# A change to a kernel

A Trainium2 kernel in Tile for eight cores. Each change is traced through the code before it is run; then its result is given, and at the end why.

## The kernel

This version passes the check below.

~~~python
import numpy as np
import ml_dtypes
from concourse import mybir
import concourse.bass as bass
from concourse.libnrt import PhysicalAddress
from concourse.replica_groups import get_dma_mask_from_physical, logical_to_physical_core_id
A = mybir.AluOpType
AF = mybir.ActivationFunctionType
AX = mybir.AxisListType
BF = mybir.dt.bfloat16
F16 = mybir.dt.float16
F32 = mybir.dt.float32
G8 = [list(range(8))]
BIG = 1.0e30
BIGK = 30000.0
N = 513
W = 128
LNSET = "natural_log_exp_and_others"
def input_shard_spec():
    return {"L0_attn_x": ("core_a", ("core_b", "hbm"), None)}
def _core_table():
    t = np.zeros((8, 128, 48), np.float32)
    for r in range(8):
        c = r % 4
        t[r, :, 44] = BIGK if c == 0 else 0.0
        t[r, :, 0] = 0.0 if c == 0 else 1.0
        for q in range(8):
            valid = (q // 4 == r // 4) and (q < r)
            t[r, :, 2 + q] = 0.0 if valid else BIG
            t[r, :, 10 + q] = -512.0 * (r - q) if valid else 0.0
            t[r, :, 18 + q] = 1.0 if valid else 0.0
            t[r, :, 26 + q] = 0.0 if valid else 1.0
            t[r, :, 34 + q] = 1.0 if q < r else 0.0
        if c:
            t[r, 2 * (r - 1), 42] = 1.0
            t[r, 2 * (r - 1) + 1, 43] = 1.0
    return t
def _mats():
    m = np.zeros((128, 5, 128), np.float32)
    m[:, 0] = np.eye(128)
    m[:, 1] = np.eye(128) - 1.0 / 128
    m[:, 2] = 1.0 / 128
    m[:, 3] = np.triu(np.ones((128, 128)), 1)
    m[:, 4] = 1.0
    return m.astype(ml_dtypes.bfloat16)
def _eye16():
    return np.stack([np.eye(128), np.ones((128, 128))], axis=1).astype(np.float16)
def _base():
    m = np.zeros((8, 64), np.float32)
    for e in range(8):
        m[:, e::8] = 512.0 * e - 2048.0
    return m.astype(ml_dtypes.bfloat16)
def _erows():
    m = np.zeros((8, 8, 128), np.float32)
    for e in range(8):
        m[e, e] = 1.0
    return m.astype(ml_dtypes.bfloat16)
VA = ["ln1_g", "ln1_b", "mix_k", "time_decay"]
VM = ["mix_v", "mix_r"]
VB = ["time_first", "ln2_g", "ln2_b", "cmix_k", "cmix_r"]
def kernel(tc, ins, outs):
    with tc.sbuf_pool(name="sb", bufs=1) as sb, tc.psum_pool(name="ps", bufs=1) as pp:
        _kernel(tc, ins, outs, sb, pp)
def _kernel(tc, ins, outs, sb, pp):
    nc = tc.nc
    V, S, P, T = nc.vector, nc.scalar, nc.gpsimd, nc.tensor
    out = outs[0]
    x0 = ins["L0_attn_x"][:, :, :].rearrange("b t c -> (b t) c")
    of = out[:, :, :].rearrange("b t c -> (b t) c")
    ctab_d = nc.inline_tensor(_core_table(), name="core_table")
    mats_d = nc.inline_tensor(_mats(), name="mats")
    eye16_d = nc.inline_tensor(_eye16(), name="eye16")
    erow_d = nc.inline_tensor(_erows(), name="erow")
    base_d = nc.inline_tensor(_base(), name="base")
    L = lambda n: ins["L0_attn_" + n]
    Fi = lambda n: ins["L0_ffn_" + n]
    def vecrow(n):
        s = L(n)
        return s[:, :, :].rearrange("a b c -> (a b) c") if len(s.shape) == 3 else s[:].rearrange("(a c) -> a c", a=1)
    def st(name, cols, dt=F32, parts=128):
        return sb.tile([parts] + (cols if isinstance(cols, list) else [cols]), dt, name=name)
    def pt(name, cols, bank, dt=F32):
        return pp.tile([128] + (cols if isinstance(cols, list) else [cols]), dt, name=name, offset=bank * 2048)
    HA, HB = (0, 257), (257, N)
    HALVES = (HA, HB)
    ex0 = st("ex0", 128, BF, parts=16)
    ex1 = st("ex1", [8, 2]); ex2 = st("ex2", [8, 2]); ex3 = st("ex3", [8, 8])
    every = [st(f"every{i}", [8, 256], BF) for i in range(2)]
    E = mybir.EngineType
    with tc.manual_schedule(engines={E.PE, E.Activation, E.DVE, E.Pool, E.SP}), \
            tc.collective(replica_groups=G8, shared_outs=[ex0[:], ex1[:], ex2[:], ex3[:], every[0][:], every[1][:]], sems=6) as cc:
        sem0, sem1, sem2, sem3, sem4, sem5 = cc.sems
        xl = st("xl", 128, BF, parts=2); x = st("x", [4, 128], BF); mats = st("mats", [5, 128], BF)
        va_ = st("va_", 128, BF, parts=8); vm_ = st("vm_", 128, BF, parts=8); vb_ = st("vb_", 128, BF, parts=8); wk = st("wk", [3, 128], BF)
        ident, cent, onesm, ltri, ones = (mats[:, i, :] for i in range(5))
        wz = st("wz", 512, BF)
        V.memset(va_[:], 0.0); V.memset(wz[:], 0.0); V.memset(vm_[:], 0.0); V.memset(vb_[:], 0.0)
        S.dma_start(out=xl[:], in_=x0[510:512, :])
        nc.sync.dma_start(out=x[:], in_=x0.rearrange("(p j) c -> p j c", j=4))
        S.dma_start(out=mats[:], in_=mats_d[:, :, :])
        for i, n in enumerate(VA):
            nc.sync.dma_start(out=va_[i:i + 1, :], in_=vecrow(n))
        S.dma_start(out=wk[:, 0, :], in_=L("w_tk")[:, :])
        S.preload_act_table_set(LNSET)
        ct = st("ct", 48)
        pid = P.partition_id()
        P.dma_start(out=ct[:], in_=ctab_d[bass.ds(pid, 1), :, :].rearrange("o p k -> p (o k)"))
        inc = cc.remote_dma_broadcast_einops(ex0[:], xl[:], remote_sem=sem0, repeat="R p f -> S (R p) f")
        cc.wait_inc(sem0, inc, acquire=[ex0[:]])
        ld = nc.sync.dma_start
        for i, n in enumerate(VM):
            ld(out=vm_[i:i + 1, :], in_=vecrow(n))
        ld(out=wk[:, 1, :], in_=L("w_tv")[:, :])
        ld(out=wk[:, 2, :], in_=L("w_tr")[:, :])
        for i, n in enumerate(VB):
            ld(out=vb_[i:i + 1, :], in_=vecrow(n))
        wg = st("wg", 8, BF); ld(out=wg[:], in_=Fi("wg")[:, :])
        wcr = st("wcr", 128, BF); ld(out=wcr[:], in_=L("w_cr")[:, :])
        wck = st("wck", 512, BF); ld(out=wck[:], in_=L("w_ck")[:, :])
        wcv = st("wcv", [4, 128], BF); ld(out=wcv[:], in_=L("w_cv")[:, :].rearrange("(p f) c -> p f c", f=4))
        base = st("base", 32, BF); P.memset(base[:], 0.0); ld(out=base[0:1, :], in_=base_d[0:1, 0:32])
        eye16 = st("eye16", [2, 128], F16); ld(out=eye16[:], in_=eye16_d[:, :, :])
        erow = st("erow", [8, 128], BF); P.memset(erow[:], 0.0); ld(out=erow[0:8, :, :], in_=erow_d[:, :, :])
        b1r = st("b1r", 512, BF); P.memset(b1r[:], 0.0); ld(out=b1r[0:8, :], in_=Fi("b1")[:, :])
        b2b = st("b2b", [8, 128], BF); ld(out=b2b[:], in_=Fi("b2")[:, :].rearrange("(o e) m -> o e m", o=1).broadcast_to([128, 8, 128]))
        w1 = st("w1", [8, 512], BF); w2 = st("w2", [8, 4, 128], BF)
        def load_experts(e):
            ld(out=w1[:, e:e + 4, :], in_=Fi("w1")[e:e + 4, :, :].rearrange("e m f -> m e f"))
            ld(out=w2[:, e:e + 4, :, :], in_=Fi("w2")[e:e + 4, :, :].rearrange("e (p f) m -> p e f m", f=4))
        wu = pt("wu", 512, 7)
        def warm(ap, n=1):
            for _ in range(n):
                T.matmul(wu[:, 0:ap.shape[1]], wz[:, 0:128], ap, start=True, stop=True)
        warm(wz[:], 9)
        epsc = st("epsc", 1); V.memset(epsc[:], 1e-5)
        c40 = st("c40", 1); V.memset(c40[:], 40.0)
        ms = st("ms", N); V.memset(ms[:, 0:1], BIGK)
        Pt = st("Pt", N, BF); V.memset(Pt[:, 0:1], 0.0)
        Aa = st("Aa", N, BF); V.memset(Aa[:, 0:1], 0.0)
        Cp = st("Cp", N, BF); V.memset(Cp[:, 0:1], 1.0)
        bs = st("bs", [5, 6]); mv = st("mv", [5, 2])
        V.memset(mv[:, 4, :], 0.0)
        for j in range(4):
            V.bn_stats(bs[:, j, :], x[:, j, :])
        for j in range(4):
            V.bn_aggr(mv[:, j, :], bs[:, j, :])
        V.bn_stats(bs[0:16, 4, :], ex0[:])
        V.bn_aggr(mv[0:16, 4, :], bs[0:16, 4, :])
        rs = st("rs", 5); nm = st("nm", 5)
        S.activation(rs[:], mv[:, :, 1], AF.Ln, bias=epsc[:])
        S.activation(rs[:], rs[:], AF.Exp, scale=-0.5)
        V.scalar_tensor_tensor(nm[:], mv[:, :, 0], -1.0, rs[:], op0=A.mult, op1=A.mult)
        xn = st("xn", [4, 128], BF); xnh = st("xnh", 128, BF, parts=16)
        for j in (0, 1):
            V.tensor_scalar(xn[:, j, :], x[:, j, :], rs[:, j:j + 1], nm[:, j:j + 1], op0=A.mult, op1=A.add)
        S.activation(xn[:, 2, :], x[:, 2, :], AF.Identity, bias=nm[:, 2:3], scale=rs[:, 2:3])
        P.tensor_scalar(xn[:, 3, :], x[:, 3, :], rs[:, 3:4], nm[:, 3:4], op0=A.mult, op1=A.add)
        pxt = pt("pxt", 512, 3, BF)
        for j in range(4):
            T.transpose(pxt[:, j * 128:(j + 1) * 128], x[:, j, :], ident)
        xT = st("xT", N, BF)
        ramp = st("ramp", N)
        P.iota(ramp[:], [[1, N]], base=0, channel_multiplier=0, allow_small_or_imprecise_dtypes=True)
        pva = pt("pva", 24, 2, BF)
        T.transpose(pva[:, 0:8], va_[:], ident[0:8, 0:8])
        vt = st("vt", 8); om = st("om", 3); vn = st("vn", 2); ctb = st("ctb", 3, BF); gm = st("gm", 2)
        V.tensor_copy(vt[:], pva[:, 0:8])
        V.tensor_scalar(om[:, 0:1], vt[:, 2:3], -1.0, 1.0, op0=A.mult, op1=A.add)
        col = {n: vt[:, i:i + 1] for i, n in enumerate(VA)}
        ph = [pt(f"ph{i}", [2, 128], i, BF) for i in range(2)]
        for j in range(4):
            T.transpose(ph[j // 2][:, j % 2, :], xn[:, j, :], ident)
        wmix = st("wmix", [8, 128], BF)
        def premix(eng, i, m, o):
            sg_, op = (-1.0, A.mult) if i == 0 else (None, A.bypass)
            eng.tensor_scalar(wmix[:, 2 * i, :], wk[:, i, :], m, sg_, op0=A.mult, op1=op)
            eng.tensor_scalar(wmix[:, 2 * i + 1, :], wk[:, i, :], o, sg_, op0=A.mult, op1=op)
        premix(V, 0, vt[:, 2:3], om[:, 0:1])
        V.tensor_scalar(xnh[:], ex0[:], rs[0:16, 4:5], nm[0:16, 4:5], op0=A.mult, op1=A.add)
        V.tensor_copy(ctb[:], ct[:, 42:45])
        V.tensor_scalar(gm[:], vt[:, 0:2], ct[:, 0:1], None, op0=A.mult)
        hT = st("hT", 514, BF)
        hv = hT[:, 2:514].rearrange("c (p j) -> c p j", j=4)
        V.tensor_scalar(hv[:, :, 0:2], ph[0][:].rearrange("c j p -> c p j"), col["ln1_g"], col["ln1_b"], op0=A.mult, op1=A.add)
        S.activation(hv[:, :, 2:4], ph[1][:].rearrange("c j p -> c p j"), AF.Identity, bias=col["ln1_b"], scale=col["ln1_g"])
        hal = pt("hal", 8, 4)
        T.matmul(hal[:, 0:2], xnh[:], ctb[0:16, 0:2], start=True, stop=True)
        T.matmul(hal[:, 2:4], ex0[:], ctb[0:16, 0:2], start=True, stop=True)
        V.tensor_scalar(hT[:, 0:2], hal[:, 0:2], gm[:, 0:1], gm[:, 1:2], op0=A.mult, op1=A.add)
        def proj(i, name, bank):
            ps = pt(name, 1024, bank)
            for lo, hi in ((0, 512), (512, 513)):
                T.matmul(ps[:, lo:hi], wmix[:, 2 * i, :], hT[:, lo + 1:hi + 1], start=True, stop=False)
                T.matmul(ps[:, lo:hi], wmix[:, 2 * i + 1, :], hT[:, lo:hi], start=False, stop=(i > 0 or lo > 0))
                if i == 0 and lo == 0:
                    T.matmul(ps[:, 0:1], ident, ctb[:, 2:3], start=False, stop=True)
            return ps
        T.transpose(pva[:, 16:24], vm_[:], ident[0:8, 0:8])
        kp = proj(0, "kp", 5)
        wramp = st("wramp", N); noff = st("noff", 8)
        V.tensor_scalar(wramp[:], ramp[:], col["time_decay"], None, op0=A.mult)
        V.tensor_scalar(noff[:], ct[:, 10:18], col["time_decay"], None, op0=A.mult)
        V.tensor_tensor(noff[:], noff[:], ct[:, 2:10], op=A.add)
        V.tensor_copy(vn[:], pva[:, 16:18])
        V.tensor_scalar(om[:, 1:3], vn[:], -1.0, 1.0, op0=A.mult, op1=A.add)
        premix(P, 2, vn[:, 1:2], om[:, 2:3])
        premix(V, 1, vn[:, 0:1], om[:, 1:2])
        S.activation(xT[:, 1:513].rearrange("c (p j) -> c p j", j=4), pxt[:].rearrange("c (j p) -> c p j", j=4), AF.Copy)
        V.tensor_copy(xT[:, 0:1], hal[:, 3:4])
        vp = proj(1, "vp", 0)
        rp = proj(2, "rp", 3)
        T.transpose(pva[:, 8:16], vb_[:], ident[0:8, 0:8])
        s1 = st("s1", 2); kwn = st("kwn", N)
        V.tensor_tensor_reduce(kwn[:, 0:512], kp[:, 0:512], wramp[:, 0:512], 1.0, BIG, A.add, A.min, accum_out=s1[:, 0:1])
        V.tensor_tensor(kwn[:, 512:513], kp[:, 512:513], wramp[:, 512:513], op=A.add)
        junk = st("junk", 512, BF)
        S.activation(junk[:], kwn[:, 0:512], AF.Exp, bias=s1[:, 0:1], scale=-1.0, accum_out=s1[:, 1:2])
        inc = cc.remote_dma_broadcast_einops(ex1[:], s1[:], remote_sem=sem1, repeat="R p f -> S p R f")
        cc.wait_inc(sem1, inc, acquire=[ex1[:]])
        d = st("d", N, F16); dp = st("dp", N, F16); dc = st("dc", N, F16)
        Ed = st("Ed", N, BF); bb = st("bb", N, BF); a_ = st("a_", N, BF); X = st("X", N, BF)
        wdec = col["time_decay"]
        def scan_ms(lo, hi):
            hi = min(hi, 512)
            V.tensor_tensor_scan(ms[:, lo + 1:hi + 1], kp[:, lo:hi], wdec.broadcast_to([128, hi - lo]),
                                 BIGK if lo == 0 else ms[:, lo:lo + 1], op0=A.min, op1=A.subtract)
        def diff(lo, hi):
            V.tensor_tensor(d[:, lo:hi], kp[:, lo:hi], ms[:, lo:hi], op=A.subtract)
            V.tensor_scalar(dp[:, lo:hi], d[:, lo:hi], 0.0, None, op0=A.max)
            V.tensor_scalar(dc[:, lo:hi], d[:, lo:hi], 40.0, None, op0=A.min)
            S.activation(bb[:, lo:hi], dp[:, lo:hi], AF.Exp, scale=-1.0)
            S.activation(Ed[:, lo:hi], dc[:, lo:hi], AF.Exp)
        def scan_pt(lo, hi):
            h2_ = min(hi, 512)
            V.tensor_scalar(a_[:, lo:hi], Ed[:, lo:hi], 1.0, None, op0=A.min)
            V.tensor_tensor_scan(Pt[:, lo + 1:h2_ + 1], a_[:, lo:h2_], bb[:, lo:h2_], 0.0 if lo == 0 else Pt[:, lo:lo + 1], op0=A.mult, op1=A.add)
        r_t = st("r_t", N); r = st("r", N, BF); vv = st("vv", N, BF)
        e1 = st("e1", 8); nmin = st("nmin", 1); e2 = st("e2", 8); pin = st("pin", 1); lin = st("lin", 1); e2s = st("e2s", 8)
        vu = st("vu", 8); eu = st("eu", 1)
        wgp = pt("wgp", 16, 2)
        wgf = st("wgf", 8); rl_ = st("rl_", [3, 16], BF)
        X1 = st("X1", N, BF); e1u = st("e1u", N, BF); t1 = st("t1", N, BF); e2v = st("e2v", N, BF)
        lx = st("lx", N); e2u = st("e2u", N, BF); lg = st("lg", N); g = st("g", N, BF)
        kwc = st("kwc", N); Ein = st("Ein", N, BF)
        CL = 1.0e18
        s2 = st("s2", 2)
        def scan_cp(lo, hi):
            hi = min(hi, 512)
            V.tensor_tensor_scan(Cp[:, lo + 1:hi + 1], e1u[:, lo:hi], e1u[:, lo:hi], 1.0 if lo == 0 else Cp[:, lo:lo + 1], op0=A.mult, op1=A.bypass)
        def scan_aa(lo, hi):
            hi = min(hi, 512)
            V.tensor_tensor(e2v[:, lo:hi], e2u[:, lo:hi], vv[:, lo:hi], op=A.mult)
            V.tensor_tensor_scan(Aa[:, lo + 1:hi + 1], e1u[:, lo:hi], e2v[:, lo:hi], 0.0 if lo == 0 else Aa[:, lo:lo + 1], op0=A.mult, op1=A.add)
        def make_x(lo, hi):
            V.tensor_tensor(X[:, lo:hi], Ein[:, lo:hi], X[:, lo:hi], op=A.add)
            V.tensor_scalar(X1[:, lo:hi], X[:, lo:hi], 1.0, CL, op0=A.max, op1=A.min)
            S.activation(lx[:, lo:hi], X1[:, lo:hi], AF.Ln)
            S.activation(e2u[:, lo:hi], lx[:, lo:hi], AF.Exp, scale=-1.0)
            V.tensor_scalar(e1u[:, lo:hi], X[:, lo:hi], 1.0, None, op0=A.min)
        def mul_x(lo, hi):
            V.tensor_tensor(X[:, lo:hi], Ed[:, lo:hi], Pt[:, lo:hi], op=A.mult)
        S.activation(vv[:], vp[:, 0:N], AF.Copy)
        scan_ms(*HA)
        T.matmul(wgp[:, 0:8], cent, wg[:], start=True, stop=True)
        diff(*HA)
        V.tensor_copy(vu[:], pva[:, 8:16])
        for i, n in enumerate(VB):
            col[n] = vu[:, i:i + 1]
        V.tensor_scalar(eu[:], col["time_first"], 80.0, -80.0, op0=A.min, op1=A.max)
        S.activation(eu[:], eu[:], AF.Exp, scale=-1.0)
        S.activation(r_t[:], rp[:, 0:N], AF.Relu, bias=c40[:])
        warm(bb[:, 0:257], 3)
        scan_ms(*HB)
        V.tensor_tensor(e1[:], ex1[:, :, 0], noff[:], op=A.add)
        V.tensor_tensor(d[:, HB[0]:N], kp[:, HB[0]:N], ms[:, HB[0]:N], op=A.subtract)
        V.tensor_reduce(nmin[:], e1[:], axis=AX.X, op=A.min)
        S.activation(e2[:], e1[:], AF.Exp, bias=nmin[:], scale=-1.0)
        V.memset(w1[0:1, 0, 0:1], 0.0)
        load_experts(0)
        load_experts(4)
        V.tensor_scalar(dp[:, HB[0]:N], d[:, HB[0]:N], 0.0, None, op0=A.max)
        V.tensor_scalar(dc[:, HB[0]:N], d[:, HB[0]:N], 40.0, None, op0=A.min)
        S.activation(bb[:, HB[0]:N], dp[:, HB[0]:N], AF.Exp, scale=-1.0)
        V.tensor_tensor_reduce(e2s[:], e2[:], ex1[:, :, 1], 1.0, 0.0, A.mult, A.add, accum_out=pin[:])
        S.activation(lin[:], pin[:], AF.Ln)
        S.activation(Ed[:, HB[0]:N], dc[:, HB[0]:N], AF.Exp)
        S.activation(wgf[:], wgp[:, 0:8], AF.Copy)
        warm(Ed[:, 0:257], 3); warm(bb[:, 257:N], 3)
        mg = st("mg", 4)
        P.tensor_tensor(mg[:, 0:1], col["cmix_r"], col["ln2_g"], op=A.mult)
        P.tensor_tensor(mg[:, 1:2], col["ln2_g"], mg[:, 0:1], op=A.subtract)
        P.tensor_tensor(mg[:, 2:3], col["cmix_k"], col["ln2_g"], op=A.mult)
        P.tensor_tensor(mg[:, 3:4], col["ln2_g"], mg[:, 2:3], op=A.subtract)
        bc = st("bc", [3], F32); bcb = st("bcb", 4, BF); nf = st("nf", 1)
        P.tensor_scalar(nf[:], ct[:, 0:1], -1.0, None, op0=A.add)
        P.tensor_scalar(bc[:, 0:1], col["cmix_k"], -1.0, 1.0, op0=A.mult, op1=A.add)
        P.tensor_scalar(bc[:, 1:2], col["cmix_r"], -1.0, 1.0, op0=A.mult, op1=A.add)
        P.tensor_scalar(bc[:, 0:2], bc[:, 0:2], col["ln2_b"], nf[:], op0=A.mult, op1=A.mult)
        P.tensor_copy(bcb[:, 0:1], col["ln2_b"])
        P.tensor_copy(bcb[:, 1:3], bc[:, 0:2])
        wcm = st("wcm", [2, 512], BF)
        for f in range(4):
            T.matmul(wgp[:, 8 + f:9 + f], wck[:, f::4], bcb[:, 0:1], start=True, stop=True)
        T.matmul(wgp[:, 12:13], wcr[:], bcb[:, 0:1], start=True, stop=True)
        fb = st("fb", 5); crb = st("crb", 1)
        P.tensor_scalar(wcm[:, 0, :], wck[:], mg[:, 2:3], None, op0=A.mult)
        P.tensor_scalar(wcm[:, 1, :], wck[:], mg[:, 3:4], None, op0=A.mult)
        P.tensor_scalar(wmix[:, 6, :], wcr[:], mg[:, 0:1], None, op0=A.mult)
        P.tensor_scalar(wmix[:, 7, :], wcr[:], mg[:, 1:2], None, op0=A.mult)
        P.tensor_copy(rl_[:, 0, 0:8], wgf[:])
        P.tensor_tensor(rl_[:, 0, 8:16], wgf[:], rl_[:, 0, 0:8], op=A.subtract)
        P.tensor_scalar(rl_[:, 1, :], rl_[:, 0, :], 2.0, None, op0=A.mult)
        cent2 = st("cent2", 128, BF)
        P.tensor_scalar(cent2[:], cent, 2.0, None, op0=A.mult)
        V.tensor_scalar(a_[:, 0:257], Ed[:, 0:257], 1.0, None, op0=A.min)
        V.scalar_tensor_tensor(lin[:], nmin[:], 40.0, lin[:], op0=A.add, op1=A.subtract)
        V.tensor_tensor_scan(Pt[:, 1:258], a_[:, 0:257], bb[:, 0:257], 0.0, op0=A.mult, op1=A.add)
        for lo, hi in HALVES:
            S.activation(kwc[:, lo:hi], kwn[:, lo:hi], AF.Relu, bias=lin[:], scale=-1.0)
            S.activation(Ein[:, lo:hi], kwc[:, lo:hi], AF.Exp, bias=c40[:], scale=-1.0)
        warm(Ed[:, 257:N], 4); warm(Ein[:, 0:257], 4); warm(vv[:, 0:512], 2)
        mul_x(*HA)
        scan_pt(*HB)
        make_x(*HA)
        mul_x(*HB)
        make_x(*HB)
        S.activation(r_t[:], r_t[:], AF.Exp, bias=c40[:], scale=-1.0)
        S.activation(r_t[:], r_t[:], AF.Ln, bias=1.0)
        warm(e1u[:, 0:257], 4); warm(e2u[:, 0:257], 4)
        scan_cp(*HA)
        scan_aa(*HA)
        V.tensor_scalar(t1[:], X[:], eu[:], CL, op0=A.mult, op1=A.min)
        S.activation(lg[:], t1[:], AF.Ln, bias=1.0)
        S.activation(g[:], lg[:], AF.Exp, scale=-1.0)
        S.activation(r[:], r_t[:], AF.Exp, scale=-1.0)
        scan_cp(*HB)
        scan_aa(*HB)
        V.tensor_copy(s2[:, 0:1], Cp[:, 512:513])
        warm(e2u[:, 257:N], 4); warm(e2v[:, 257:512], 5)
        V.tensor_copy(s2[:, 1:2], Aa[:, 512:513])
        warm(Aa[:, 0:512], 3)
        inc = cc.remote_dma_broadcast_einops(ex2[:], s2[:], remote_sem=sem2, repeat="R p f -> S p R f")
        cc.wait_inc(sem2, inc, acquire=[ex2[:]])
        rg = st("rg", N, BF); hg = st("hg", N, BF); rgv = st("rgv", N, BF); hA = st("hA", N, BF); hC = st("hC", N, BF)
        V.tensor_tensor(rg[:], r[:], g[:], op=A.mult)
        V.tensor_tensor(hg[:], r[:], rg[:], op=A.subtract)
        V.tensor_tensor(hA[:], hg[:], Aa[:, 0:N], op=A.mult)
        P.tensor_tensor(rgv[:], rg[:], vv[:], op=A.mult)
        A8 = st("A8", 8); B8 = st("B8", 8); sc8 = st("sc8", 8)
        V.tensor_tensor(A8[:], ex2[:, :, 0], ct[:, 18:26], op=A.mult)
        V.tensor_tensor(B8[:], ex2[:, :, 1], ct[:, 18:26], op=A.mult)
        V.tensor_tensor(A8[:], A8[:], ct[:, 26:34], op=A.add)
        V.tensor_tensor_scan(sc8[:], A8[:], B8[:], 0.0, op0=A.mult, op1=A.add)
        centa = st("centa", 128, BF)
        V.tensor_scalar(centa[:], cent, sc8[:, 7:8], None, op0=A.mult)
        for lo, hi in HALVES:
            V.tensor_tensor(hC[:, lo:hi], hg[:, lo:hi], Cp[:, lo:hi], op=A.mult)
        V.tensor_copy(fb[:], wgp[:, 8:13])
        V.tensor_scalar(crb[:], fb[:, 4:5], 40.0, None, op0=A.add)
        P.tensor_scalar(rl_[:, 2, :], rl_[:, 0, :], sc8[:, 7:8], None, op0=A.mult)
        zt = pt("zt", [4, 128], 3); zl = pt("zl", [4, 8], 4)
        ckv = st("ckv", 512, BF)
        zterms = [(xT, cent2[:], 1, 1), (rgv, cent, 0, 1), (hA, cent, 0, 1), (hC, centa[:], 2, 1), (ckv, cent, 0, 0)]
        def zmm(i):
            t, m, w, o = zterms[i]
            for j in range(4):
                lh = t[:, o + j:o + 512:4]
                T.matmul(zl[:, j, :], lh, rl_[:, w, 0:8], start=(i == 0 and j == 0), stop=False)
                T.matmul(zl[:, j, :], lh, rl_[:, w, 8:16], start=False, stop=(i == 4 and j == 3))
                if i < 4:
                    T.matmul(zt[:, j, :], lh, m, start=(i == 0 and j == 0), stop=False)
            if i == 4:
                for j in range(4):
                    T.matmul(zt[:, j, :], t[:, o + j:o + 512:4], m, start=False, stop=(j == 3))
        zmm(0)
        xc = [pt(f"xc{i}", 512, 5 + i) for i in range(2)]
        terms = [(cent, xT), (cent, hA), (cent, rgv), (centa[:], hC)]
        for i, (m, t) in enumerate(terms):
            for q, (lo, hi) in enumerate(HALVES):
                T.matmul(xc[q][:, 0:hi - lo], m, t[:, lo:hi], start=(i == 0), stop=(i == 3))
        vr = [pt(f"vr{i}", 512, i) for i in range(2)]
        sq = st("sq", N, BF); r2 = st("r2", N); h2 = st("h2", N, BF)
        for q, (lo, hi) in enumerate(HALVES):
            S.activation(sq[:, lo:hi], xc[q][:, 0:hi - lo], AF.Square)
            T.matmul(vr[q][:, 0:hi - lo], onesm, sq[:, lo:hi], start=True, stop=True)
        zmm(1); zmm(2); zmm(3)
        warm(sq[:, 0:512], 2)
        for q, (lo, hi) in enumerate(HALVES):
            S.activation(r2[:, lo:hi], vr[q][:, 0:hi - lo], AF.Ln, bias=epsc[:])
            S.activation(r2[:, lo:hi], r2[:, lo:hi], AF.Exp, scale=-0.5)
            V.tensor_tensor(h2[:, lo:hi], xc[q][:, 0:hi - lo], r2[:, lo:hi], op=A.mult)
        kk = [st(f"kk{q}", [4, 256], BF) for q in range(2)]
        rl = [st(f"rl{q}", [4, 256], BF) for q in range(2)]
        ckb = ((2, 0), (7, 5))
        ck = [[pt(f"ck{q}{i}", [2, 256], ckb[q][i]) for i in range(2)] for q in range(2)]
        crp = pt("crp", [2, 256], 1)
        kvp = pt("kvp", [2, 256], 6)
        cr = st("cr", 512, BF); crt = st("crt", 512)
        def ckmm(q, f):
            c = ck[q][f // 2][:, f % 2, :]
            lo = 256 * q
            first, last = f % 2 == 0, f % 2 == 1
            T.matmul(c, wcm[:, 0, f::4], h2[:, lo + 1:lo + 257], start=first, stop=False)
            T.matmul(c, wcm[:, 1, f::4], h2[:, lo:lo + 256], start=False, stop=(q == 1 and last))
            if q == 0:
                T.matmul(c[:, 0:1], wck[:, f::4], bcb[:, 1:2], start=False, stop=last)
        def crmm(q):
            lo = 256 * q
            T.matmul(crp[:, q, :], wmix[:, 6, :], h2[:, lo + 1:lo + 257], start=True, stop=False)
            T.matmul(crp[:, q, :], wmix[:, 7, :], h2[:, lo:lo + 256], start=False, stop=(q == 1))
            if q == 0:
                T.matmul(crp[:, 0, 0:1], wcr[:], bcb[:, 2:3], start=False, stop=True)
        for q in range(2):
            sl = slice(256 * q, 256 * q + 256)
            crmm(q)
            for f in range(4):
                ckmm(q, f)
            V.tensor_scalar(crt[:, sl], crp[:, q, :], fb[:, 4:5], -40.0, op0=A.add, op1=A.max)
            for f in (0, 1):
                S.activation(rl[q][:, f, :], ck[q][0][:, f, :], AF.Relu, bias=fb[:, f:f + 1])
            for f in (2, 3):
                V.tensor_scalar(rl[q][:, f, :], ck[q][1][:, f - 2, :], fb[:, f:f + 1], 0.0, op0=A.add, op1=A.max)
            S.activation(crt[:, sl], crt[:, sl], AF.Exp, scale=-1.0)
            S.activation(crt[:, sl], crt[:, sl], AF.Ln, bias=1.0)
            S.activation(cr[:, sl], crt[:, sl], AF.Exp, scale=-1.0)
            if q == 0:
                P.tensor_tensor(kk[q][:, 0:2, :], rl[q][:, 0:2, :], rl[q][:, 0:2, :], op=A.mult)
            else:
                V.tensor_tensor(kk[q][:, 0:2, :], rl[q][:, 0:2, :], rl[q][:, 0:2, :], op=A.mult)
            V.tensor_tensor(kk[q][:, 2:4, :], rl[q][:, 2:4, :], rl[q][:, 2:4, :], op=A.mult)
        wu2 = pt("wu2", 512, 0)
        def warm2(ap, n=1):
            for _ in range(n):
                T.matmul(wu2[:, 0:ap.shape[1]], wz[:, 0:128], ap, start=True, stop=True)
        warm2(rl[1][:, 0:2, :].rearrange("p f c -> p (f c)"), 2)
        for q in range(2):
            for f in range(4):
                T.matmul(kvp[:, q, :], wcv[:, f, :], kk[q][:, f, :], start=(f == 0), stop=(f == 3))
            if q == 0:
                warm2(rl[1][:, 2:4, :].rearrange("p f c -> p (f c)"), 2)
        warm2(kk[1][:, 2:4, :].rearrange("p f c -> p (f c)"), 3)
        for q in range(2):
            V.tensor_tensor(ckv[:, 256 * q:256 * q + 256], cr[:, 256 * q:256 * q + 256], kvp[:, q, :], op=A.mult)
        zmm(4)
        warm2(ckv[:, 0:512], 4)
        zb = st("zb", [4, 128], BF); zs = st("zs", 128); va4 = st("va4", 4); rs4 = st("rs4", 4)
        for j in range(4):
            S.activation(zs[:], zt[:, j, :], AF.Square, accum_out=va4[:, j:j + 1])
        S.activation(rs4[:], va4[:], AF.Ln, bias=epsc[:], scale=1.0 / 128)
        S.activation(rs4[:], rs4[:], AF.Exp, scale=-0.5)
        for j in range(4):
            S.activation(zb[:, j, :], zt[:, j, :], AF.Copy, scale=rs4[:, j:j + 1])
        mx = st("mx", 4); sh = st("sh", [4, 8]); oh0 = st("oh0", [4, 8]); oh = st("oh", [4, 8], BF); rev = st("rev", [4, 8]); mx2 = st("mx2", 4)
        bc8 = lambda t: t[:].unsqueeze(2).broadcast_to([128, 4, 8])
        P.iota(rev[:], [[0, 4], [-1, 8]], base=8, channel_multiplier=0, allow_small_or_imprecise_dtypes=True)
        iof = st("iof", [8, 128], F16)
        P.iota(iof[:], [[512, 8], [1, 128]], base=-2048, channel_multiplier=0, allow_small_or_imprecise_dtypes=True)
        iop = st("iop", 8)
        P.iota(iop[:], [[512, 8]], base=-2048, channel_multiplier=1, allow_small_or_imprecise_dtypes=True)
        iob = st("iob", 8)
        P.iota(iob[:], [[512, 8]], base=-2048, channel_multiplier=0, allow_small_or_imprecise_dtypes=True)
        V.tensor_reduce(mx[:], zl[:], axis=AX.X, op=A.max)
        V.tensor_tensor(oh0[:], zl[:], bc8(mx), op=A.is_ge)
        V.tensor_tensor(oh0[:], oh0[:], rev[:], op=A.mult)
        V.tensor_reduce(mx2[:], oh0[:], axis=AX.X, op=A.max)
        V.tensor_tensor(oh[:], rev[:], bc8(mx2), op=A.is_equal)
        V.tensor_tensor(sh[:], zl[:], bc8(mx), op=A.subtract)
        cnp = pt("cnp", [5, 8], 7)
        warm2(ckv[:, 0:512], 1)
        T.matmul(cnp[:, 0:4, :], ones, base[:], start=True, stop=False)
        for j in range(4):
            T.matmul(cnp[:, 0:4, :], ltri, oh[:, j:j + 1, :].broadcast_to([128, 4, 8]), start=False, stop=False)
        for j in range(3):
            T.matmul(cnp[:, j + 1:4, :], ident, oh[:, j:j + 1, :].broadcast_to([128, 3 - j, 8]), start=False, stop=False)
        for j in range(4):
            T.matmul(cnp[:, 4, :], ones, oh[:, j, :], start=False, stop=(j == 3))
        warm2(oh[:].rearrange("p j e -> p (j e)"), 1)
        warm2(ckv[:, 0:512], 2)
        pm = st("pm", [4, 8]); slot = st("slot", 4); cnt = st("cnt", 8)
        V.tensor_tensor(pm[:], cnp[:, 0:4, :], oh[:], op=A.mult)
        V.tensor_reduce(slot[:], pm[:], axis=AX.X, op=A.add)
        dg = st("dg", [4, 128], F16); srow = st("srow", 512, F16)
        for j in range(4):
            P.tensor_scalar(dg[:, j, :], eye16[:, 0, :], slot[:, j:j + 1], None, op0=A.mult)
        Pm = st("Pm", [4, 8, 128], BF); xs = st("xs", [8, 128], BF)
        xsp = [pt(f"xsp{i}", [2, 128], b) for i, b in enumerate((1, 5, 6, 0))]
        def onehot(lo, hi):
            for j in range(4):
                V.tensor_scalar(Pm[:, j, lo:hi, :], iof[:, lo:hi, :], slot[:, j:j + 1], None, op0=A.is_equal)
        def gather(i):
            for j in range(4):
                T.matmul(xsp[i][:], zb[:, j, :], Pm[:, j, 2 * i:2 * i + 2, :], start=(j == 0), stop=(j == 3))
        eg = st("eg", [4, 8]); sg = st("sg", 4); gate = st("gate", 4)
        V.tensor_tensor(sh[:], sh[:], bc8(rs4), op=A.mult)
        onehot(0, 2)
        V.tensor_copy(cnt[:], cnp[:, 4, :])
        gather(0)
        S.activation(eg[:], sh[:], AF.Exp)
        S.preload_act_table_set("gelu_apprx_tanh_and_others")
        onehot(2, 4)
        V.tensor_copy(xs[:, 0:2, :], xsp[0][:])
        gather(1)
        onehot(4, 8)
        V.tensor_copy(xs[:, 2:4, :], xsp[1][:])
        inc = cc.remote_dma_broadcast_einops(ex3[:], cnt[:], remote_sem=sem3, repeat="R p f -> S p R f")
        cc.wait_inc(sem3, inc, acquire=[ex3[:]])
        srp = pt("srp", 512, 2)
        acc = pt("acc", [4, 128], 2)
        PmT = st("PmT", [8, 512], BF)
        x4 = st("x4", [4, 128])
        ys = st("ys", [8, 128], BF); h = st("h", [8, 4, 128], BF)
        hp = [pt(f"hp{e}", [4, 128], (4, 7, 1)[e % 3]) for e in range(8)]
        yp = [pt(f"yp{e}", 128, (5, 6, 0)[e % 3]) for e in range(8)]
        def up(e):
            for f in range(4):
                T.matmul(hp[e][:, f, :], b1r[:, f::4], erow[:, e, :], start=(f == 0), stop=False)
            for f in range(4):
                T.matmul(hp[e][:, f, :], w1[:, e, f::4], xs[:, e, :], start=False, stop=(f == 3))
            S.activation(h[:, e], hp[e][:], AF.Gelu_apprx_tanh)
        def down(e):
            for f in range(4):
                T.matmul(yp[e][:], h[:, e, f, :], w2[:, e, f, :], start=(f == 0), stop=(f == 3))
            V.tensor_tensor(ys[:, e, :], yp[e][:], b2b[:, e, :], op=A.add)
        def comb(e):
            for j in range(4):
                T.matmul(acc[:, j, :], PmT[:, e, j * 128:(j + 1) * 128], ys[:, e, :], start=(e == 0 and j == 0), stop=(e == 7 and j == 3))
        def pmt(e):
            V.tensor_scalar(PmT[:, e, :], srow[:], iop[:, e:e + 1], None, op0=A.is_equal)
        up(0)
        T.matmul(srp[:], eye16[:, 1, :], dg[:].rearrange("p j t -> p (j t)"), start=True, stop=True)
        gather(2)
        S.activation(xs[:, 4:6, :], xsp[2][:], AF.Copy)
        S.activation(srow[:], srp[:], AF.Copy)
        up(1)
        gather(3)
        S.activation(xs[:, 6:8, :], xsp[3][:], AF.Copy)
        up(2)
        down(0)
        pmt(0); pmt(1)
        up(3)
        down(1)
        pmt(2)
        for j in range(2):
            S.activation(x4[:, j, :], zt[:, j, :], AF.Copy, scale=rs4[:, j:j + 1])
        comb(0)
        up(4)
        down(2)
        pmt(3)
        comb(1)
        up(5)
        for j in range(2, 4):
            S.activation(x4[:, j, :], zt[:, j, :], AF.Copy, scale=rs4[:, j:j + 1])
        down(3)
        pmt(4)
        comb(2)
        up(6)
        down(4)
        pmt(5); pmt(6); pmt(7)
        comb(3)
        up(7)
        down(5)
        pmr = st("pmr", [8, 8]); pre = st("pre", 8); gk = st("gk", 4)
        V.tensor_reduce(sg[:], eg[:], axis=AX.X, op=A.add)
        V.reciprocal(gate[:], sg[:])
        top = st("top", 1, mybir.dt.int32, parts=1)
        V.tensor_reduce(top[:], cnt[0:1, :], axis=AX.X, op=A.max)
        V.tensor_tensor(pmr[:], ex3[:], ct[:, 34:42].unsqueeze(2).broadcast_to([128, 8, 8]), op=A.mult)
        V.tensor_reduce(pre[:], pmr[:].rearrange("p r e -> p e r"), axis=AX.X, op=A.add)
        V.tensor_tensor(pre[:], pre[:], iob[:], op=A.subtract)
        V.tensor_tensor(pm[:], oh[:], pre[:].unsqueeze(1).broadcast_to([128, 4, 8]), op=A.mult)
        comb(4)
        down(6)
        V.tensor_reduce(gk[:], pm[:], axis=AX.X, op=A.add)
        V.tensor_tensor(gk[:], gk[:], slot[:], op=A.add)
        V.tensor_scalar(gk[:], gk[:], 512.0, None, op0=A.is_lt)
        V.tensor_tensor(gk[:], gk[:], gate[:], op=A.mult)
        comb(5)
        down(7)
        comb(6)
        comb(7)
        novf = nc.values_load(top[0:1, 0:1], engines=[E.PE, E.Activation, E.DVE], min_val=0, max_val=512)
        with tc.If(novf > W):
            bse = st("bse", 4); okm = st("okm", 4); mk = st("mk", [4, 8]); xo = st("xo", 512, BF); ho = st("ho", [4, 512], BF)
            V.tensor_tensor(pm[:], oh[:], iob[:].unsqueeze(1).broadcast_to([128, 4, 8]), op=A.mult)
            V.tensor_reduce(bse[:], pm[:], axis=AX.X, op=A.add)
            V.tensor_tensor(okm[:], slot[:], bse[:], op=A.subtract)
            V.scalar_tensor_tensor(okm[:], okm[:], float(W), gk[:], op0=A.is_ge, op1=A.mult)
            V.tensor_tensor(mk[:], oh[:], bc8(okm), op=A.mult)
            xop = pt("xop", 512, 4, BF)
            for j in range(4):
                T.transpose(xop[:, j * 128:(j + 1) * 128], zb[:, j, :], ident)
            V.tensor_copy(xo[:], xop[:])
            for e in range(8):
                for f in range(4):
                    ph2 = pt(f"ph2_{e}_{f}", 512, (7, 1)[f % 2])
                    T.matmul(ph2[:], w1[:, e, f::4], xo[:], start=True, stop=False)
                    T.matmul(ph2[:], b1r[:, f::4], erow[:, e, 0:1].broadcast_to([128, 512]), start=False, stop=True)
                    S.activation(ho[:, f, :], ph2[:], AF.Gelu_apprx_tanh)
                for j in range(4):
                    py2 = pt(f"py2_{e}_{j}", 128, (5, 6)[j % 2])
                    T.matmul(py2[:], onesm, b2b[:, e, :], start=True, stop=False)
                    for f in range(4):
                        T.matmul(py2[:], ho[:, f, j * 128:(j + 1) * 128], w2[:, e, f, :], start=False, stop=(f == 3))
                    V.scalar_tensor_tensor(x4[:, j, :], py2[:], mk[:, j, e:e + 1], x4[:, j, :], op0=A.mult, op1=A.add)
        S.preload_act_table_set(LNSET)
        o = st("o", [4, 128]); bs5 = st("bs5", [4, 6]); mv5 = st("mv5", [4, 2]); rs5 = st("rs5", 4); nm5 = st("nm5", 4)
        o5 = [st(f"o5{i}", [2, 128], BF) for i in range(2)]
        def stats(i):
            for j in (2 * i, 2 * i + 1):
                V.scalar_tensor_tensor(o[:, j, :], acc[:, j, :], gk[:, j:j + 1], x4[:, j, :], op0=A.mult, op1=A.add)
            for j in (2 * i, 2 * i + 1):
                V.bn_stats(bs5[:, j, :], o[:, j, :])
            for j in (2 * i, 2 * i + 1):
                V.bn_aggr(mv5[:, j, :], bs5[:, j, :])
            sl = slice(2 * i, 2 * i + 2)
            S.activation(rs5[:, sl], mv5[:, sl, 1], AF.Ln, bias=epsc[:])
            S.activation(rs5[:, sl], rs5[:, sl], AF.Exp, scale=-0.5)
        def shift(i):
            sl = slice(2 * i, 2 * i + 2)
            V.scalar_tensor_tensor(nm5[:, sl], mv5[:, sl, 0], -1.0, rs5[:, sl], op0=A.mult, op1=A.mult)
        def scaled(eng, j):
            dst = o5[j // 2][:, j % 2, :]
            if eng is S:
                S.activation(dst, o[:, j, :], AF.Identity, bias=nm5[:, j:j + 1], scale=rs5[:, j:j + 1])
            else:
                V.tensor_scalar(dst, o[:, j, :], rs5[:, j:j + 1], nm5[:, j:j + 1], op0=A.mult, op1=A.add)
        stats(0)
        for j in (2, 3):
            V.scalar_tensor_tensor(o[:, j, :], acc[:, j, :], gk[:, j:j + 1], x4[:, j, :], op0=A.mult, op1=A.add)
        shift(0)
        scaled(S, 0)
        for j in (2, 3):
            V.bn_stats(bs5[:, j, :], o[:, j, :])
        scaled(V, 1)
        for j in (2, 3):
            V.bn_aggr(mv5[:, j, :], bs5[:, j, :])
        S.activation(rs5[:, 2:4], mv5[:, 2:4, 1], AF.Ln, bias=epsc[:])
        S.activation(rs5[:, 2:4], rs5[:, 2:4], AF.Exp, scale=-0.5)
        shift(1)
        scaled(V, 2)
        scaled(S, 3)
        flat = lambda i: o5[i][:].rearrange("p j c -> p (j c)")
        ov_ = of.rearrange("(r p i j) c -> i p r (j c)", p=128, r=8, i=2)
        for arm in tc.SwitchCoreId([E.Pool, E.SP, E.Activation], n=128):
            me = arm.logical % 8
            to = PhysicalAddress.from_phys(logical_to_physical_core_id(arm.logical - me, 0))
            if me:
                for i, sem in ((0, sem4), (1, sem5)):
                    cc.remote_dma(every[i][:, me, :], flat(i), remote_sem=sem, pid=to.pnc, routing_id=to.rid,
                                  dma_engine_mask=get_dma_mask_from_physical(arm.pa.phys, to.phys))
            else:
                total = sum(bin(get_dma_mask_from_physical(logical_to_physical_core_id(arm.logical + r, 0), to.phys)).count("1") for r in range(1, 8))
                for i, eng, sem in ((0, nc.sync, sem4), (1, S, sem5)):
                    cc.wait_inc(sem, total, acquire=[every[i][:]])
                    eng.dma_start(out=ov_[i][:, 0, :], in_=flat(i))
                    eng.dma_start(out=ov_[i][:, 1:8, :], in_=every[i][:, 1:8, :])
~~~

## The check

Each version is built for the chip and then run in the instruction-level simulator with its race detector on. The run must end, and the outputs must be finite and agree with the reference within bounds. A version can fail by a data race, a semaphore race, a deadlock, NaN or inf, wrong values, a read of memory that it has not written, or a refusal by the build. The simulator fills memory that was never written with NaN and refuses most reads of bytes that still belong to an earlier tile. Tile gives a tile its slot at its first write; tiles of one tag take their slots in the order in which the code first writes them, while other ready work may be reordered; a deadlock over slots is found when the kernel is built.

## Change 1, to the kernel above

~~~diff
--- before.py
+++ after.py
@@ -13,6 +13,7 @@
 G8 = [list(range(8))]
 BIG = 1.0e30
 BIGK = 30000.0
+ALPHA = 0.5
 N = 513
 W = 128
 LNSET = "natural_log_exp_and_others"
@@ -53,7 +54,7 @@
 def _erows():
     m = np.zeros((8, 8, 128), np.float32)
     for e in range(8):
-        m[e, e] = 1.0
+        m[e, e] = 1.0 / (128.0 * ALPHA)
     return m.astype(ml_dtypes.bfloat16)
 VA = ["ln1_g", "ln1_b", "mix_k", "time_decay"]
 VM = ["mix_v", "mix_r"]
@@ -302,7 +303,7 @@
         for f in range(4):
             T.matmul(wgp[:, 8 + f:9 + f], wck[:, f::4], bcb[:, 0:1], start=True, stop=True)
         T.matmul(wgp[:, 12:13], wcr[:], bcb[:, 0:1], start=True, stop=True)
-        fb = st("fb", 5); crb = st("crb", 1)
+        fb = st("fb", 5)
         P.tensor_scalar(wcm[:, 0, :], wck[:], mg[:, 2:3], None, op0=A.mult)
         P.tensor_scalar(wcm[:, 1, :], wck[:], mg[:, 3:4], None, op0=A.mult)
         P.tensor_scalar(wmix[:, 6, :], wcr[:], mg[:, 0:1], None, op0=A.mult)
@@ -322,6 +323,7 @@
         mul_x(*HA)
         scan_pt(*HB)
         make_x(*HA)
+        S.activation(fb[:], wgp[:, 8:13], AF.Copy)
         mul_x(*HB)
         make_x(*HB)
         S.activation(r_t[:], r_t[:], AF.Exp, bias=c40[:], scale=-1.0)
@@ -336,9 +338,7 @@
         scan_cp(*HB)
         scan_aa(*HB)
         V.tensor_copy(s2[:, 0:1], Cp[:, 512:513])
-        warm(e2u[:, 257:N], 4); warm(e2v[:, 257:512], 5)
         V.tensor_copy(s2[:, 1:2], Aa[:, 512:513])
-        warm(Aa[:, 0:512], 3)
         inc = cc.remote_dma_broadcast_einops(ex2[:], s2[:], remote_sem=sem2, repeat="R p f -> S p R f")
         cc.wait_inc(sem2, inc, acquire=[ex2[:]])
         rg = st("rg", N, BF); hg = st("hg", N, BF); rgv = st("rgv", N, BF); hA = st("hA", N, BF); hC = st("hC", N, BF)
@@ -355,8 +355,6 @@
         V.tensor_scalar(centa[:], cent, sc8[:, 7:8], None, op0=A.mult)
         for lo, hi in HALVES:
             V.tensor_tensor(hC[:, lo:hi], hg[:, lo:hi], Cp[:, lo:hi], op=A.mult)
-        V.tensor_copy(fb[:], wgp[:, 8:13])
-        V.tensor_scalar(crb[:], fb[:, 4:5], 40.0, None, op0=A.add)
         P.tensor_scalar(rl_[:, 2, :], rl_[:, 0, :], sc8[:, 7:8], None, op0=A.mult)
         zt = pt("zt", [4, 128], 3); zl = pt("zl", [4, 8], 4)
         ckv = st("ckv", 512, BF)
@@ -373,11 +371,22 @@
                 for j in range(4):
                     T.matmul(zt[:, j, :], t[:, o + j:o + 512:4], m, start=False, stop=(j == 3))
         zmm(0)
+        w1c = st("w1c", [8, 512], BF)
+        def fold(e, eng, bank):
+            ps = pt(f"w1p{e}", 512, bank)
+            T.matmul(ps[:], cent, w1[:, e, :], start=True, stop=False)
+            T.matmul(ps[:], erow[:, e, :], b1r[:], start=False, stop=True)
+            return ps
+        folds = [fold(e, None, b) for e, b in enumerate((0, 1, 0, 1, 0, 7, 2, 1))]
+        for e in (0, 1, 2, 3, 4, 7):
+            S.activation(w1c[:, e, :], folds[e][:], AF.Copy)
         xc = [pt(f"xc{i}", 512, 5 + i) for i in range(2)]
         terms = [(cent, xT), (cent, hA), (cent, rgv), (centa[:], hC)]
         for i, (m, t) in enumerate(terms):
             for q, (lo, hi) in enumerate(HALVES):
                 T.matmul(xc[q][:, 0:hi - lo], m, t[:, lo:hi], start=(i == 0), stop=(i == 3))
+        for e in (5, 6):
+            V.tensor_copy(w1c[:, e, :], folds[e][:])
         vr = [pt(f"vr{i}", 512, i) for i in range(2)]
         sq = st("sq", N, BF); r2 = st("r2", N); h2 = st("h2", N, BF)
         for q, (lo, hi) in enumerate(HALVES):
@@ -482,14 +491,17 @@
         dg = st("dg", [4, 128], F16); srow = st("srow", 512, F16)
         for j in range(4):
             P.tensor_scalar(dg[:, j, :], eye16[:, 0, :], slot[:, j:j + 1], None, op0=A.mult)
-        Pm = st("Pm", [4, 8, 128], BF); xs = st("xs", [8, 128], BF)
-        xsp = [pt(f"xsp{i}", [2, 128], b) for i, b in enumerate((1, 5, 6, 0))]
+        Pm = st("Pm", [4, 9, 128], BF); xs = st("xs", [9, 128], BF)
+        xsp = [pt(f"xsp{i}", [2 + i // 3, 128], b) for i, b in enumerate((1, 5, 6, 0))]
         def onehot(lo, hi):
             for j in range(4):
-                V.tensor_scalar(Pm[:, j, lo:hi, :], iof[:, lo:hi, :], slot[:, j:j + 1], None, op0=A.is_equal)
+                V.tensor_scalar(Pm[:, j, lo:hi, :], iof[:, lo:hi, :] if lo < 8 else iof[:, 4:5, :], (slot if lo < 8 else slx)[:, j:j + 1], None, op0=A.is_equal)
         def gather(i):
             for j in range(4):
-                T.matmul(xsp[i][:], zb[:, j, :], Pm[:, j, 2 * i:2 * i + 2, :], start=(j == 0), stop=(j == 3))
+                T.matmul(xsp[i][:, 0:2, :], zb[:, j, :], Pm[:, j, 2 * i:2 * i + 2, :], start=(j == 0), stop=(j == 3))
+            if i == 3:
+                for j in range(4):
+                    T.matmul(xsp[i][:, 2, :], zb[:, j, :], Pm[:, j, 8, :], start=(j == 0), stop=(j == 3))
         eg = st("eg", [4, 8]); sg = st("sg", 4); gate = st("gate", 4)
         V.tensor_tensor(sh[:], sh[:], bc8(rs4), op=A.mult)
         onehot(0, 2)
@@ -498,42 +510,56 @@
         S.activation(eg[:], sh[:], AF.Exp)
         S.preload_act_table_set("gelu_apprx_tanh_and_others")
         onehot(2, 4)
-        V.tensor_copy(xs[:, 0:2, :], xsp[0][:])
+        V.tensor_scalar(xs[:, 0:2, :], xsp[0][:], ALPHA, None, op0=A.add)
         gather(1)
+        top = st("top", 1); hot = st("hot", 8); bas = st("bas", 1); slx = st("slx", 4); iopx = st("iopx", 1)
+        eix = st("eix", 1, mybir.dt.int32, parts=1); over = st("over", 1, mybir.dt.int32, parts=1); ovr = st("ovr", 8); ovs = st("ovs", 2)
+        w1x = st("w1x", 512, BF); w2x = st("w2x", [4, 128], BF); b2x = st("b2x", 128, BF)
+        V.tensor_reduce(top[:], cnt[:], axis=AX.X, op=A.max)
+        V.tensor_scalar(hot[:], cnt[:], top[:], None, op0=A.is_ge)
+        V.scalar_tensor_tensor(hot[:], iob[:], 4096.0, hot[:], op0=A.add, op1=A.mult)
+        V.tensor_reduce(bas[:], hot[:], axis=AX.X, op=A.max)
+        V.tensor_scalar(eix[:], bas[0:1, :], 1.0 / 512, -4.0, op0=A.mult, op1=A.add)
         onehot(4, 8)
-        V.tensor_copy(xs[:, 2:4, :], xsp[1][:])
+        V.tensor_scalar(bas[:], bas[:], 4096.0 - W, None, op0=A.subtract)
+        V.tensor_scalar(slx[:], slot[:], bas[:], None, op0=A.subtract)
+        onehot(8, 9)
+        V.tensor_scalar(iopx[:], iop[:, 4:5], bas[:], None, op0=A.add)
+        hix = P.value_load(eix[0:1, 0:1], min_val=0, max_val=7)
+        P.dma_start(out=w1x[:], in_=w1c[:, bass.ds(hix, 1), :].rearrange("p o f -> p (o f)"))
+        P.dma_start(out=w2x[:], in_=w2[:, bass.ds(hix, 1), :, :].rearrange("p o f m -> p (o f) m"))
+        P.dma_start(out=b2x[:], in_=b2b[:, bass.ds(hix, 1), :].rearrange("p o m -> p (o m)"))
+        V.tensor_scalar(xs[:, 2:4, :], xsp[1][:], ALPHA, None, op0=A.add)
         inc = cc.remote_dma_broadcast_einops(ex3[:], cnt[:], remote_sem=sem3, repeat="R p f -> S p R f")
         cc.wait_inc(sem3, inc, acquire=[ex3[:]])
         srp = pt("srp", 512, 2)
         acc = pt("acc", [4, 128], 2)
-        PmT = st("PmT", [8, 512], BF)
+        PmT = st("PmT", [9, 512], BF)
         x4 = st("x4", [4, 128])
-        ys = st("ys", [8, 128], BF); h = st("h", [8, 4, 128], BF)
-        hp = [pt(f"hp{e}", [4, 128], (4, 7, 1)[e % 3]) for e in range(8)]
-        yp = [pt(f"yp{e}", 128, (5, 6, 0)[e % 3]) for e in range(8)]
+        ys = st("ys", [9, 128], BF); h = st("h", [9, 4, 128], BF)
+        hp = [pt(f"hp{e}", [4, 128], (4, 7, 1)[e % 3]) for e in range(9)]
+        yp = [pt(f"yp{e}", 128, (5, 6, 0)[e % 3]) for e in range(9)]
         def up(e):
             for f in range(4):
-                T.matmul(hp[e][:, f, :], b1r[:, f::4], erow[:, e, :], start=(f == 0), stop=False)
-            for f in range(4):
-                T.matmul(hp[e][:, f, :], w1[:, e, f::4], xs[:, e, :], start=False, stop=(f == 3))
+                T.matmul(hp[e][:, f, :], (w1c[:, e, :] if e < 8 else w1x[:])[:, f::4], xs[:, e, :], start=(f == 0), stop=(f == 3))
             S.activation(h[:, e], hp[e][:], AF.Gelu_apprx_tanh)
         def down(e):
             for f in range(4):
-                T.matmul(yp[e][:], h[:, e, f, :], w2[:, e, f, :], start=(f == 0), stop=(f == 3))
-            V.tensor_tensor(ys[:, e, :], yp[e][:], b2b[:, e, :], op=A.add)
+                T.matmul(yp[e][:], h[:, e, f, :], w2[:, e, f, :] if e < 8 else w2x[:, f, :], start=(f == 0), stop=(f == 3))
+            V.tensor_tensor(ys[:, e, :], yp[e][:], b2b[:, e, :] if e < 8 else b2x[:], op=A.add)
         def comb(e):
             for j in range(4):
-                T.matmul(acc[:, j, :], PmT[:, e, j * 128:(j + 1) * 128], ys[:, e, :], start=(e == 0 and j == 0), stop=(e == 7 and j == 3))
+                T.matmul(acc[:, j, :], PmT[:, e, j * 128:(j + 1) * 128], ys[:, e, :], start=(e == 0 and j == 0), stop=(e == 8 and j == 3))
         def pmt(e):
-            V.tensor_scalar(PmT[:, e, :], srow[:], iop[:, e:e + 1], None, op0=A.is_equal)
+            V.tensor_scalar(PmT[:, e, :], srow[:], iop[:, e:e + 1] if e < 8 else iopx[:], None, op0=A.is_equal)
         up(0)
         T.matmul(srp[:], eye16[:, 1, :], dg[:].rearrange("p j t -> p (j t)"), start=True, stop=True)
         gather(2)
-        S.activation(xs[:, 4:6, :], xsp[2][:], AF.Copy)
+        S.activation(xs[:, 4:6, :], xsp[2][:], AF.Copy, bias=ALPHA)
         S.activation(srow[:], srp[:], AF.Copy)
         up(1)
         gather(3)
-        S.activation(xs[:, 6:8, :], xsp[3][:], AF.Copy)
+        S.activation(xs[:, 6:9, :], xsp[3][:], AF.Copy, bias=ALPHA)
         up(2)
         down(0)
         pmt(0); pmt(1)
@@ -555,46 +581,57 @@
         comb(2)
         up(6)
         down(4)
-        pmt(5); pmt(6); pmt(7)
+        pmt(5); pmt(6)
         comb(3)
         up(7)
         down(5)
+        pmt(7)
+        comb(4)
+        up(8)
+        down(6)
+        pmt(8)
+        comb(5)
         pmr = st("pmr", [8, 8]); pre = st("pre", 8); gk = st("gk", 4)
         V.tensor_reduce(sg[:], eg[:], axis=AX.X, op=A.add)
         V.reciprocal(gate[:], sg[:])
-        top = st("top", 1, mybir.dt.int32, parts=1)
-        V.tensor_reduce(top[:], cnt[0:1, :], axis=AX.X, op=A.max)
+        V.tensor_scalar(ovr[:], cnt[:], float(W), 0.0, op0=A.subtract, op1=A.max)
+        V.tensor_reduce(ovs[:, 0:1], ovr[:], axis=AX.X, op=A.add)
+        V.tensor_scalar(ovs[:, 1:2], top[:], float(W), 0.0, op0=A.subtract, op1=A.max)
+        V.tensor_scalar(ovs[:, 1:2], ovs[:, 1:2], 128.0, None, op0=A.min)
+        V.tensor_tensor(over[:], ovs[0:1, 0:1], ovs[0:1, 1:2], op=A.subtract)
         V.tensor_tensor(pmr[:], ex3[:], ct[:, 34:42].unsqueeze(2).broadcast_to([128, 8, 8]), op=A.mult)
         V.tensor_reduce(pre[:], pmr[:].rearrange("p r e -> p e r"), axis=AX.X, op=A.add)
         V.tensor_tensor(pre[:], pre[:], iob[:], op=A.subtract)
         V.tensor_tensor(pm[:], oh[:], pre[:].unsqueeze(1).broadcast_to([128, 4, 8]), op=A.mult)
-        comb(4)
-        down(6)
+        down(7)
         V.tensor_reduce(gk[:], pm[:], axis=AX.X, op=A.add)
         V.tensor_tensor(gk[:], gk[:], slot[:], op=A.add)
         V.tensor_scalar(gk[:], gk[:], 512.0, None, op0=A.is_lt)
         V.tensor_tensor(gk[:], gk[:], gate[:], op=A.mult)
-        comb(5)
-        down(7)
         comb(6)
+        down(8)
         comb(7)
-        novf = nc.values_load(top[0:1, 0:1], engines=[E.PE, E.Activation, E.DVE], min_val=0, max_val=512)
-        with tc.If(novf > W):
+        comb(8)
+        novf = nc.values_load(over[0:1, 0:1], engines=[E.PE, E.Activation, E.DVE], min_val=0, max_val=512)
+        with tc.If(novf > 0):
             bse = st("bse", 4); okm = st("okm", 4); mk = st("mk", [4, 8]); xo = st("xo", 512, BF); ho = st("ho", [4, 512], BF)
             V.tensor_tensor(pm[:], oh[:], iob[:].unsqueeze(1).broadcast_to([128, 4, 8]), op=A.mult)
             V.tensor_reduce(bse[:], pm[:], axis=AX.X, op=A.add)
             V.tensor_tensor(okm[:], slot[:], bse[:], op=A.subtract)
             V.scalar_tensor_tensor(okm[:], okm[:], float(W), gk[:], op0=A.is_ge, op1=A.mult)
+            V.tensor_scalar(bse[:], slx[:], 0.0, None, op0=A.is_ge)
+            V.scalar_tensor_tensor(bse[:], slx[:], 128.0, bse[:], op0=A.is_lt, op1=A.mult)
+            V.tensor_tensor(bse[:], bse[:], okm[:], op=A.mult)
+            V.tensor_tensor(okm[:], okm[:], bse[:], op=A.subtract)
             V.tensor_tensor(mk[:], oh[:], bc8(okm), op=A.mult)
             xop = pt("xop", 512, 4, BF)
             for j in range(4):
                 T.transpose(xop[:, j * 128:(j + 1) * 128], zb[:, j, :], ident)
-            V.tensor_copy(xo[:], xop[:])
+            V.tensor_scalar(xo[:], xop[:], ALPHA, None, op0=A.add)
             for e in range(8):
                 for f in range(4):
                     ph2 = pt(f"ph2_{e}_{f}", 512, (7, 1)[f % 2])
-                    T.matmul(ph2[:], w1[:, e, f::4], xo[:], start=True, stop=False)
-                    T.matmul(ph2[:], b1r[:, f::4], erow[:, e, 0:1].broadcast_to([128, 512]), start=False, stop=True)
+                    T.matmul(ph2[:], w1c[:, e, f::4], xo[:], start=True, stop=True)
                     S.activation(ho[:, f, :], ph2[:], AF.Gelu_apprx_tanh)
                 for j in range(4):
                     py2 = pt(f"py2_{e}_{j}", 128, (5, 6)[j % 2])
~~~

### Trace

1. The diff, hunk by hunk.
 - `ALPHA = 0.5`; `_erows` diagonal becomes 1/64.
 - `crb` removed from the `fb` line.
 - `S.activation(fb[:], wgp[:, 8:13], AF.Copy)` added after `make_x(*HA)`. It reads bank 2.
 - Three `warm` calls (e2u, e2v, Aa) removed, which wrote `wu`, bank 7.
 - The old V copy of `fb`, and `crb`, removed.
 - `w1c` and eight `w1p{e}` tiles added in banks 0,1,0,1,0,7,2,1, with S copies for 0,1,2,3,4,7 and V copies for 5,6 after the `xc` matmuls.
 - `Pm`, `xs`, `xsp[3]`, `PmT`, `ys`, `h`, `hp`, `yp` gain a ninth entry; `onehot` and `gather` follow.
 - New tiles `hot`, `bas`, `slx`, `eix`, `w1x`, `w2x`, `b2x` and others; three Pool DMAs with a register index.
 - `up` drops the bias matmuls; `xs` adds ALPHA.
 - `top` becomes `over`; the branch condition and its masks change.

2. Algebra of the fold. `fold` computes cent.T @ w1 plus erow.T @ b1r, that is, w1 with its column mean removed plus b1/64 in every row. With `xs` = z + 0.5, the centred part contributes nothing from the 0.5, the bias part gives 128·0.5·b1/64 = b1, and z·(b1/64) vanishes because z is centred. `erow` has no other reader once both b1 matmuls go. An empty slot gives 0.5 in each row, hence b1, as before. Closed.

3. Hot expert numbers. `iob` is 512e−2048, plus 4096 gives 512e+2048, at least 2048, so the max over masked entries is a busiest expert. `eix` = (512e+2048)/512 − 4 = e, in 0..7. `bas` minus 3968 is 512e−1920, the slot base plus 128. `slx` = slot − bas lies in 0..127 for the second block, and `iof[:, 4:5, :]` holds 0..127. `iopx` = p + bas matches `srow`. The numbers agree.

4. Is `slx` bound before `onehot` uses it? `onehot(8, 9)` is called after `slx = st(...)` and its write; earlier calls have lo < 8. Likewise `w1x` is written by the DMA before `up(8)`, and `w1c` by both copy loops. Closed.

5. `xsp[3]` is [3,128] fp32, 1536 bytes, in bank 0. The third column's group opens with start=True after the first group closed. The Trainium skill's PSUM page says such a start clears bits, not data, so the first two columns keep their sums. Closed. SBUF growth is about 8 KiB for `w1c` and some 6 KiB of small tiles; small beside 208 KiB.

6. How does an overlapping tile in a bank get ordered? The starting kernel answers: `wgp` and `pva` both sit in bank 2 at offset 4096. `T.matmul(wgp[:, 0:8], cent, wg[:], ...)` is written before `V.tensor_copy(vu[:], pva[:, 8:16])`. The matmul writes bytes 0..31 and `pva[:, 8:16]` is bytes 16..31. If order followed only the lines, `vu` would get router numbers; this version passes, so the later tile's first write waits until every access of the earlier tile is done, including one printed below it. That costs nothing there because the reader is on DVE and needs only work issued earlier.

7. Folds in banks 0 and 1 under this rule. `w1p0` (bank 0) waits on `vp`'s reader, the S copy of `vv`, long past. `w1p2` waits for S's copy of `folds[0]`, printed later, but on S: S needs only `w1p0`. Then `w1p3` waits on copy 1, `w1p4` on copy 2, `w1p7` on copy 3. S does 0,1,2,3,4,7 in that order before `sq`. `vr[0]` and `vr[1]` wait on copies 4 and 7. No cycle there.

8. Fold 6, bank 2. Predecessor `wgp`: the last accessor was the V copy of `fb`; now it is the S copy after `make_x(*HA)`, reading columns 8..12, written by PE before. S runs it well before the folds. `ck[0][0]` then waits on the V copy of fold 6. Closed.

9. Fold 5, bank 7. Predecessor is `wu = pt("wu", 512, 7)`. Which accesses of `wu` remain? Removed: e2u, e2v and Aa warms. Remaining after the folds, in lines between two hunks and so unaltered: `zmm(1); zmm(2); zmm(3)` and then `warm(sq[:, 0:512], 2)`, which writes `wu[:, 0:512]`. So `wu`'s last access lies behind the folds.

10. Question: can that late write close before fold 5? PE's order under `manual_schedule` over E.PE is the printed one: `zmm(0)`, folds 0..7, `xc`, `vr`, `zmm(1..3)`, warm(sq). Fold 5's first write must wait for `wu`'s release; the release needs `warm(sq)`, which is on the same PE queue further back. The Trainium skill's TensorE page says matmuls start and complete in program order. `warm(sq)` also needs `sq`, from `xc`, after fold 5. PE waits for itself. Bank 7 had no other tenant before `ck[1][0]`, after `warm(sq)`, in the earlier version, so no cycle existed there.

11. Could `warm(sq)` instead just overwrite after the V copy of fold 5? That would hold if overlap followed printed order only, but step 6 excludes that reading, and under it fold 2 would also overwrite fold 0 before S copies it, since all eight matmul pairs are printed before any copy.

12. The tail: `hp[8]` in bank 1 waits on `h[5]`, `yp[8]` in bank 0 on `ys[5]`, both earlier. `acc` waits on `srow`. The `If` masks subtract the tokens in the extra block, and `over` counts what is left. No further cycle found.

13. Weighing: arithmetic and the extra block hold; the single fault is `w1p5` placed in bank 7 while `wu` is still to be written by `warm(sq[:, 0:512], 2)`. It does not depend on timing, and a deadlock over slots shows at build. The forecast is a deadlock.

Verdict before the run: it deadlocks (chance of passing: 12 in 100).

### Result

The version deadlocked.

~~~text
concourse.bass_interp.DeadlockException: Deadlock detected!
Tile w1p5_499 (needed by I-500, InstMatmult from kernel.py::377) is waiting for a slot of tag 'offset=14336 bytes=2048 bufs=1 align_bytes=32' of pool 'ps' (bufs=1); all of that tag's slots are held by wu_170.
If the tiles on a line above must be live at the same time, raise bufs= for their tag or give some of them another tag.
If tiles on the same bytes must be live at the same time, give one of them other bytes, for example with offset= or a larger ring window.
Core 0, ins I-501, InstMatmult from kernel.py::378 deadlocked waiting for instruction I-500, InstMatmult from kernel.py::377 to start in instruction I-501
Core 0, ins I-503, InstMatmult from kernel.py::377 deadlocked waiting for instruction I-501, InstMatmult from kernel.py::378 to start in instruction I-503
Core 0, ins I-504, InstMatmult from kernel.py::378 deadlocked waiting for instruction I-503, InstMatmult from kernel.py::377 to start in instruction I-504
Core 0, ins I-506, InstMatmult from kernel.py::377 deadlocked waiting for instruction I-504, InstMatmult from kernel.py::378 to start in instruction I-506
Core 0, ins I-513, InstActivation from kernel.py::382 deadlocked waiting for instruction I-507, InstMatmult from kernel.py::378 to complete in instruction I-513
Core 0, ins I-516, InstMatmult from kernel.py::387 deadlocked waiting for instruction I-507, InstMatmult from kernel.py::378 to start in instruction I-516
Core 0, ins I-517, InstMatmult from kernel.py::387 deadlocked waiting for instruction I-516, InstMatmult from kernel.py::387 to start in instruction I-517
Core 0, ins I-518, InstMatmult from kernel.py::387 deadlocked waiting for instruction I-516, InstMatmult from kernel.py::387 to start in instruction I-518
Core 0, ins I-518, InstMatmult from kernel.py::387 deadlocked waiting for instruction I-517, InstMatmult from kernels/tile
~~~

## Trying a fix

Step 10 found it: w1p5_499, first written by I-500, wants bank 7 (offset 14336), held by wu_170 until warm(sq[:, 0:512], 2), further back on PE. A separate bank 7 tile for that warm ends wu before the folds and keeps fold 5's bank.

~~~diff
--- before.py
+++ after.py
@@ -394,5 +394,7 @@
             T.matmul(vr[q][:, 0:hi - lo], onesm, sq[:, lo:hi], start=True, stop=True)
         zmm(1); zmm(2); zmm(3)
-        warm(sq[:, 0:512], 2)
+        wu3 = pt("wu3", 512, 7)
+        for _ in range(2):
+            T.matmul(wu3[:], wz[:, 0:128], sq[:, 0:512], start=True, stop=True)
         for q, (lo, hi) in enumerate(HALVES):
             S.activation(r2[:, lo:hi], vr[q][:, 0:hi - lo], AF.Ln, bias=epsc[:])
~~~

The last write of wu is now the e2u warm, before the folds. The new tile waits only for the DVE copy of fold 5, which needs no later PE work, and ck[1][0] follows it. Bank 7 still takes 2048 bytes. Folded weights in bfloat16, the register-indexed loads and the ninth block have not run yet and carry the remaining risk, which is moderate. Chance of passing: 84 in 100.

The patched version passed the check.

The run confirms that ending `wu` before the folds removes the deadlock, and the rest of the change passed with it; the patched version was not run on a chip. The patch cures the fault and keeps the change, its bank for fold 5 and both warm-up matmuls, which now wait for DVE's copy of fold 5. Placing fold 5 in bank 2 instead looks possible, with fold 6 waiting for that copy, but was not tested.

## Why change 1 failed

A tile placed by offset keeps its bytes until its last access, and a later tile on those bytes makes its first write only after that, wherever the access is printed. Of tiles placed by offset that overlap, Tile keeps the first writes in program order. Before the change nothing else was written in bank 7 until `ck[1][0]`, which comes after the `sq` warm-up, so PE's order and the order of the tiles agreed.

On a chip. The build stops while the instructions are being ordered, so no program exists and nothing reaches a chip.

The trace in hindsight. Steps 9 and 10 decided it, and they hold. Step 6 inferred the rule from the overlap of `wgp` and `pva`; the first run bears it out for `wu`, and the pass shows that folds waiting for copies printed below them build, as step 7 expected.

Step 1 is wrong at two spots. It says "`xsp[3]`, ... gain a ninth entry", but `2 + i // 3` gives that tile a third slice, as step 5 has it. It also says "`top` becomes `over`", but `top` stays, now as a float tile on all partitions, and the new `over` replaces it in `nc.values_load`.

The patched version keeps the arithmetic and the tail of steps 2 to 5 and 12, and it passed the simulator's check. No second fault showed.

To carry over. When a new tile is placed by offset on bytes of an older tile, find the older tile's last access, warm-up matmuls included; if it follows the new tile's first write on an engine whose order `manual_schedule` fixes, or waits for that write in any other way, the build deadlocks.
